# A change to a kernel

A Trainium2 kernel in raw Bass. Each change is traced through the code before it is run; then its result is given, and at the end why.

## The inputs

The reference program's inputs, by name, type and shape:

~~~text
x: float32 [16, 128, 256]
ctx_2048: float32 [16, 128, 256]
itok_BxS_0_1023: int32 [16, 128]
L0_attn_W_qkv: float32 [768, 256]
L0_attn_W_o: float32 [256, 256]
L0_xattn_W_kvc: float32 [256, 64]
L0_xattn_W_dq: float32 [256, 96]
L0_xattn_W_uq: float32 [96, 2048]
L0_xattn_W_qr: float32 [96, 1024]
L0_xattn_W_uk: float32 [64, 2048]
L0_xattn_W_kr: float32 [64, 64]
L0_xattn_W_uv: float32 [64, 2048]
L0_xattn_W_o: float32 [2048, 256]
L0_ffn_gate_w: float32 [16, 256]
L0_ffn_w_gate: float32 [16, 256, 176]
L0_ffn_w_up: float32 [16, 256, 176]
L0_ffn_w_down: float32 [16, 176, 256]
L0_ffn_sw_gate: float32 [256, 352]
L0_ffn_sw_up: float32 [256, 352]
L0_ffn_sw_down: float32 [352, 256]
~~~

## The kernel

This version passes the check below. Parts that the changes do not touch are left out, as marked.

~~~python
from contextlib import ExitStack
import numpy as np
import concourse.bass as bass
from concourse import mybir
ALU = mybir.AluOpType
ACT = mybir.ActivationFunctionType
AX = mybir.AxisListType
F32 = mybir.dt.float32
BF16 = mybir.dt.bfloat16
I32 = mybir.dt.int32
U32 = mybir.dt.uint32
P = 128
TILES, CM = 16, 256
CC = CM // P
H, HD = 16, 16
VW = 32
KVC, QC, R = 64, 96, 64
XHD = 128
LOOKBACK = 8
NEG = -1e30
E, TOPK, EI, CAP = 16, 4, 176, 128
SI = 352
SH = SI // 2
ROWW = CM + E + 1
NTOK = TILES * P
SCALE_A = HD ** -0.5
SCALE_B = float(np.float32(1.0) / np.sqrt(XHD + R).astype(np.float32))
RMS_EPS = 1.1920929e-07
LN_EPS = 1e-5
NOSLOT = 4096
D_RING = 4
def layer(nc, io, y_out):
    ctx = ExitStack()
    with ctx:
        def sb(name, shape, dt=F32):
            return ctx.enter_context(nc.sbuf_tensor(name, shape, dt))
        def sem(name):
            return ctx.enter_context(nc.semaphore(name))
        slots_dram = nc.dram_tensor("slots_dram", (E * CAP, ROWW), F32, kind="Internal").ap()
        y_dram = [nc.dram_tensor(f"y{n}_dram", (NTOK + P, CM), F32, kind="Internal").ap() for n in range(2)]
# ... lines 41 to 48 left out
        minus_half = sb("minus_half", [P, 2 * H])
# ... lines 50 to 147 left out
        e_act = sb("e_act", [P, 2, EI])
        e_mid = sb("e_mid", [P, 2, EI])
        e_midT = sb("e_midT", [EI // 2, 2, 2, P])
        e_out = sb("e_out", [P, 2, CM])
        uqT = score_b[:, 0:12, :].rearrange("p a b -> p (a b)").rearrange("p (h q) -> p h q", q=QC)
        ukT = prob_b[:, 0:8, :].rearrange("p a b -> p (a b)").rearrange("p (h q) -> p h q", q=KVC)
        uvT = prob_b[:, 8:16, :].rearrange("p a b -> p (a b)").rearrange("p (h q) -> p h q", q=KVC)
        wox_lo = prob_bT[:, :, :].rearrange("p a b -> p (a b)").rearrange("p (h o) -> p h o", o=CM)
        wox_hi = [q[:, :, :].rearrange("p a b -> p (a b)").rearrange("p (h o) -> p h o", o=CM) for q in (qq_e, qq_o)]
        empty_row = ex[:, 0, :]
        halves = [t[:, 8 * g:8 * g + 8, :].rearrange("p a b -> p (a b)")
                  for t in (score_b, prob_b, prob_bT, prob_a) for g in range(2)]
        fin_in = (halves[0:4], halves[4:8])
        fin_out = [t[:, :, :].rearrange("p a b -> p (a b)") for t in (qq_e, qq_o)] + [
            qr_cos[:, :, :].rearrange("p a b -> p (a b)"), qr_sin[:, :, :].rearrange("p a b -> p (a b)")]
        fin_mv = sb("fin_mv", [P, 4, 2])
        fin_stats = sb("fin_stats", [P, 4, 6])
        fin_var = sb("fin_var", [P, 4])
        fin_rstd = sb("fin_rstd", [P, 4])
        bank = [ctx.enter_context(nc.psum_tensor(f"bank{i}", [P, 512], F32)) for i in range(8)]
        SA, SB, SC = bank[0:4], bank[4:7], bank[7]
        const_in = sem("const_in")
        waited = sem("waited")
        wqkv_in, wlate_in = sem("wqkv_in"), sem("wlate_in")
        wqk_in, wvo_in = sem("wqk_in"), sem("wvo_in")
        zeros_out = sem("zeros_out")
        dve_setup = sem("dve_setup")
        pool_zeros = sem("pool_zeros")
        empty_in = sem("empty_in")
        wqk_psum = sem("wqk_psum")
        wqk_sb = sem("wqk_sb")
        wvo_psum = sem("wvo_psum")
        wvo_sb = sem("wvo_sb")
        xT_in, x_in_s, ctxT_in, seg_in = sem("xT_in"), sem("x_in_s"), sem("ctxT_in"), sem("seg_in")
        (chain_a_rope, chain_a_att, chain_a_norm, chain_b_latent, chain_b_mask, chain_b_max, chain_b_att,
         chain_b_norm, chain_c_top, chain_c_choose, chain_c_slot, chain_c_mid, chain_d_mid, chain_e_norm) = (
            sem(f"chain_{n}") for n in ("a_rope", "a_att", "a_norm", "b_latent", "b_mask", "b_max", "b_att",
                                        "b_norm", "c_top", "c_choose", "c_slot", "c_mid", "d_mid", "e_norm"))
        chain_a_rs, chain_a_rstd, chain_b_rstd, chain_e_rstd, chain_seen = (
            sem(f"chain_{n}") for n in ("a_rs", "a_rstd", "b_rstd", "e_rstd", "seen"))
        a_qk_psum = sem("a_qk_psum")
        a_qkv = sem("a_qkv")
# ... lines 190 to 238 left out
        c_logit = sem("c_logit")
# ... lines 240 to 243 left out
        c_slot = sem("c_slot")
# ... lines 245 to 247 left out
        c_mid = sem("c_mid")
# ... lines 249 to 263 left out
        e_var, e_rstd, e_done, final_out = sem("e_var"), sem("e_rstd"), sem("e_done"), sem("final_out")
        def at(eng, s, value):
            if not isinstance(value, int) or value > 0:
                eng.wait_ge(s, value)
        def link(eng, s, base):
            n = [0]
            def f(ins):
                n[0] += 1
                ins.then_inc(s, 1)
                eng.wait_ge(s, base + n[0])
            return f
        def two_ago(e, i, back):
            if isinstance(i, int):
                return e - 1
            return e - 1 if back <= 2 else e
        def alone(eng):
            eng.sem_inc(waited, 1)
        def earlier_pairs(i, k):
            return 2 * i + (k - 3) // 2
        def run_steps(step, eng):
            step(0, None, None)
            step(1, 0, None)
            step(2, 1, 0)
            with eng.Fori(3, TILES) as i:
                step(i, i - 1, i - 2)
            step(None, TILES - 1, TILES - 2)
            step(None, None, TILES - 1)
        def run_experts(step, eng):
            for k in range(D_RING):
                step(0, k)
            with eng.Fori(1, E // D_RING) as i:
                for k in range(D_RING):
                    step(i, k)
            for k in range(3):
                step(E // D_RING, k)
        def have(i, k, n):
            if isinstance(i, int):
                return 0 <= D_RING * i + k - n < E
            return True
        block = ctx.enter_context(nc.Block())
        @block.sync
        def _(eng):
            chunked = "(c p) n -> p c n"
            def load_xT(t):
                eng.dma_start(xT[:, :, :], io["xT"][bass.ds(t, 1), :, :].rearrange(
                    "b (c p) s -> p (b c) s", p=P)).then_inc(xT_in, 16)
            def load(dst, name, s):
                eng.dma_start(dst[:, :, :], io[name].rearrange(chunked, p=P)).then_inc(s, 16)
# ... lines 312 to 336 left out
            def load_expert(i, k):
                e = D_RING * i + k
                at(eng, d_gu_psum, e - D_RING + 1 if not isinstance(i, int) or i else 0)
                eng.dma_start(ew[:, k, :, :], io["ew"][bass.ds(e, 1), :, :].rearrange(
                    "e (c p) n -> p (e c) n", p=P)).then_inc(ew_in[k], 16)
            def load_slots(i, k):
                e = D_RING * i + k
                at(eng, d_copied, e - D_RING + 1 if not isinstance(i, int) or i else 0)
                at(eng, d_xT_psum, e - D_RING + 1 if not isinstance(i, int) or i else 0)
                eng.dma_start(ex[:, k, :], slots_dram[bass.ds(e * CAP, CAP), :]).then_inc(ex_in[k], 16)
            for k in range(D_RING):
                load_expert(0, k)
            def store_shared(t):
                eng.wait_ge(c_y, t + 1)
                eng.dma_start(y_dram[0][bass.ds(t * P, P), :], row[:, 0:CM]).then_inc(y_out_s, 16)
                eng.dma_start(y_dram[1][bass.ds(t * P, P), :], y_sb[:, :]).then_inc(y_out_s, 16)
# ... lines 353 to 382 left out
            for g in range(4):
                for n in range(2):
                    yv = y_dram[n][0:NTOK, :].rearrange(tokens, p=P, j=4)
                    eng.dma_start(fin_in[n][g], yv[g]).then_inc(yl_in[g], 16)
            for g in range(4):
                eng.wait_ge(e_done, g + 1)
                eng.dma_start(ov[g], fin_out[g]).then_inc(final_out, 16)
            eng.wait_ge(final_out, 16 * 4)
        @block.tensor
        def _(eng):
            def turn(out, in_):
                return eng.transpose(out, in_, ident[0:in_.shape[0], 0:in_.shape[0]])
# ... lines 395 to 400 left out
            def a_project_v(t):
                for c in range(CC):
                    mm = eng.matmul(SA[1][:, 0:CM], xT[:, c, :], wqkv[:, c, 2 * CM:3 * CM],
                                    start=c == 0, stop=c == CC - 1)
                mm.then_inc(a_qkv, 1)
            def a_turn(t):
                if isinstance(t, int) and t == 0:
                    eng.wait_ge(const_in, 16 * 10)
                eng.wait_ge(a_qk, t + 1)
                at(eng, a_attT, t)
                for s in range(2):
                    for g in range(4):
                        heads = qk_pad[:, H * s + 4 * g:H * s + 4 * g + 4, :].rearrange("p h d -> p (h d)")
                        mm = turn(SA[2 + s][:, P * g:P * g + P], heads)
                    mm.then_inc(a_tr, 1)
            def a_scores(t, g):
                if g == 0:
                    eng.wait_ge(a_qT, t + 1)
                    eng.wait_ge(a_kT, t + 1)
                    eng.wait_ge(a_v, t + 1)
                for j in range(4):
                    rows = slice(32 * j, 32 * j + HD)
                    mm = eng.matmul(SA[j][:, P * g:P * g + P], kT[rows, g, :], qT[rows, g, :],
                                    start=True, stop=True)
                mm.then_inc(a_score, 1)
# ... lines 426 to 432 left out
            def a_turn_raw(t):
                eng.wait_ge(a_raw, t + 1)
                for g in range(4):
                    mm = turn(SA[2][:, P * g:P * g + P], att_raw[:, g, :])
                mm.then_inc(a_raw_turned, 1)
            def a_turn_out(t):
                eng.wait_ge(a_att, t + 1)
                for c in range(CC):
                    mm = turn(SA[3][:, P * c:P * c + P], att_a[:, P * c:P * c + P])
                mm.then_inc(a_attT_psum, 1)
# ... lines 443 to 472 left out
            def b_queries(t, half):
                eng.wait_ge(b_qc, t + 1)
                for use, bk in enumerate((SB[1], SB[2], SB[0])):
# ... lines 476 to 481 left out
                    for j in range(4):
                        pair = slice(P * (4 * half + j), P * (4 * half + j) + P)
                        w = wqk[:, pair] if use == 2 else wqr[:, use, pair]
                        mm = eng.matmul(bk[:, P * j:P * j + P], w, qcT[:, :], start=True, stop=True)
                    mm.then_inc(b_q_psum, 1)
            def b_scores(t, g):
                if g % 2 == 0:
                    eng.wait_ge(b_rope, 4 * t + 2 + g)
                    eng.wait_ge(b_nope, 2 * t + 1 + g // 2)
                if g < 2:
                    eng.wait_ge(b_rot, 4 * t + 3 + g)
                elif g == 3:
                    eng.wait_ge(b_score, 4 * t + 1)
                for j in range(4):
                    h = 4 * g + j
                    qq, kk = (qq_e, kk_e) if h % 2 == 0 else (qq_o, kk_o)
                    mm = eng.matmul(SB[(1 + g) % 3][:, P * j:P * j + P], qq[:, h // 2, :], kk[:, :],
                                    start=True, stop=True)
                mm.then_inc(b_score_psum, 1)
# ... lines 501 to 508 left out
            def b_values(t, half):
                eng.wait_ge(b_pT, 4 * t + 2 + 2 * half)
                for odd in range(2):
                    heads = prob_bT[:, 8 * half + odd:8 * half + 8:2, :]
                    mm = eng.matmul(SB[half][KVC * odd:KVC * odd + KVC, :].rearrange("p (j q) -> p j q", q=P),
                                    v_b[:, :], heads, start=True, stop=True)
                mm.then_inc(b_av, 1)
            def b_out(t, half):
                eng.wait_ge(b_attT, 2 * t + half + 1)
                for j in range(4 * half, 4 * half + 4):
                    mm = eng.matmul(SB[0][:, 0:CM], att_bT[:, j, :], wvo[:, j, :],
                                    start=j == 0, stop=j == H // 2 - 1)
                if half == 1:
                    mm.then_inc(b_wo, 1)
            def c_turn(t):
                eng.wait_ge(b_x2, t + 1)
                at(eng, c_y, t)
                for c in range(CC):
                    mm = turn(SC[:, P * c:P * c + P], x2[:, P * c:P * c + P])
                mm.then_inc(c_xT_psum, 1)
            def c_router(t):
                eng.wait_ge(c_xT, t + 1)
                for c in range(CC):
                    mm = eng.matmul(SC[:, 0:E], x2T[:, c, :], wgate[:, c, :], start=c == 0, stop=c == CC - 1)
                mm.then_inc(c_logit_psum, 1)
            def c_up(t, half):
                if half == 0:
                    eng.wait_ge(c_logit, t + 1)
                else:
                    eng.wait_ge(c_mid, 2 * t + 1)
                for c in range(CC):
                    mm = eng.matmul(SC[:, 0:2 * SH], x2T[:, c, :], wsh[:, c, 2 * SH * half:2 * SH * (half + 1)],
                                    start=c == 0, stop=c == CC - 1)
                mm.then_inc(c_gu_psum, 1)
            def c_ranks(t):
                eng.wait_ge(c_chosen, t + 1)
                eng.wait_ge(c_mid, 2 * t + 2)
                eng.matmul(SC[:, 0:E], earlier[:, :], chosen_bf[:, :], start=True, stop=False)
                eng.matmul(SC[:, 0:E], ones_bf[:, :], seen_bf[:, :], start=False, stop=True).then_inc(c_rank, 1)
            def c_turn_mid(t):
                eng.wait_ge(c_slot, t + 1)
                for c in range(3):
                    n = min(P, SI - P * c)
                    mm = turn(SC[0:n, P * c:P * c + P], sh_mid[:, P * c:P * c + n])
                mm.then_inc(c_midT_psum, 1)
            def c_out(t):
                eng.wait_ge(c_midT, t + 1)
                for c in range(3):
                    n = min(P, SI - P * c)
                    mm = eng.matmul(SC[:, 0:CM], sh_midT[0:n, c, :], wshd[0:n, c, :], start=c == 0, stop=c == 2)
                mm.then_inc(c_down, 1)
            def multiply_wqk():
                eng.wait_ge(wqk_in, 16 * 2)
                for h in range(H):
                    mm = eng.matmul(bank[4 + h // 8][0:QC, KVC * (h % 8):KVC * (h % 8) + KVC], uqT[:, h, :],
                                    ukT[:, h, :], start=True, stop=True)
                    if h % 8 == 7:
                        mm.then_inc(wqk_psum, 1)
# ... lines 567 to 577 left out
            def step(a, b, c):
# ... lines 579 to 584 left out
                if b is None and c is None:
                    multiply_wqk()
                if b is not None:
                    b_latent(b)
                if c is not None:
                    c_turn(c)
                if b is not None:
                    b_queries(b, 0)
                if c is not None:
                    c_router(c)
                if b is not None:
                    b_queries(b, 1)
                    b_scores(b, 0)
                    b_scores(b, 1)
                if c is not None:
                    c_up(c, 0)
                if a is not None:
                    a_turn(a)
                if b is not None:
                    b_scores(b, 2)
                    b_scores(b, 3)
                if a is not None:
                    a_scores(a, 0)
                    a_scores(a, 1)
                if b is not None:
                    b_turn(b, 0)
                if a is not None:
                    a_scores(a, 2)
                    a_scores(a, 3)
                if b is None and c is None:
                    multiply_wvo()
                if b is not None:
                    b_turn(b, 1)
                if c is not None:
                    c_up(c, 1)
                if b is not None:
                    b_turn(b, 2)
                    b_turn(b, 3)
                if a is not None:
                    a_values(a)
                if b is not None:
                    b_values(b, 0)
                if a is not None:
                    a_turn_raw(a)
                if b is not None:
                    b_values(b, 1)
                if c is not None:
                    c_ranks(c)
                if a is not None:
                    a_turn_out(a)
                if b is not None:
                    b_out(b, 0)
                if a is not None:
                    a_out(a)
                if b is not None:
                    b_out(b, 1)
                if c is not None:
                    c_turn_mid(c)
                    c_out(c)
            eng.wait_ge(wqkv_in, 16)
            run_steps(step, eng)
            def expert(i, k):
                if have(i, k, 0):
                    e = D_RING * i + k
                    eng.wait_ge(ex_in[k], 16 * (i + 1))
                    at(eng, d_xT, two_ago(e, i, 0))
                    for c in range(CC):
                        mm = turn(bank[k % 2][:, P * c:P * c + P], ex[:, k, P * c:P * c + P])
                    mm.then_inc(d_xT_psum, 1)
                if have(i, k, 1):
                    e, s = D_RING * i + k - 1, (k - 1) % D_RING
                    eng.wait_ge(ew_in[s], 16 * (i + 1 if k >= 1 else i))
                    eng.wait_ge(d_xT, e + 1)
# ... lines 658 to 682 left out
        def _(eng):
            def a_value_copy(t):
                eng.wait_ge(a_qkv, t + 1)
                at(eng, a_av, t)
                eng.activation(v_a[:, :, 0:HD], SA[1][:, 0:CM].rearrange("p (h d) -> p h d", d=HD),
                               ACT.Copy).then_inc(a_v, 1)
            def a_q_copy(t):
                eng.wait_ge(a_tr, 2 * t + 1)
                at(eng, a_score, 4 * t)
                eng.activation(qT[:, :, :], SA[2][:, :].rearrange("p (g q) -> p g q", q=P),
                               ACT.Copy).then_inc(a_qT, 1)
            def a_k_copy(t):
                eng.wait_ge(a_tr, 2 * t + 2)
                at(eng, a_score, 4 * t)
                eng.activation(kT[:, :, :], SA[3][:, :].rearrange("p (g q) -> p g q", q=P),
                               ACT.Copy).then_inc(a_kT, 1)
            def a_raw_copy(t):
                eng.wait_ge(a_av, t + 1)
                at(eng, a_raw_turned, t)
                eng.activation(att_raw[:, :, :], SA[0][:, :].rearrange("p (g q) -> p g q", q=P),
                               ACT.Copy).then_inc(a_raw, 1)
            def a_exps(t):
                eng.wait_ge(a_score, 4 * t + 4)
                at(eng, a_av, t)
                for j in range(4):
                    eng.activation(prob_a[:, 4 * j:4 * j + 4, :], SA[j][:, :].rearrange("p (g q) -> p g q", q=P),
                                   ACT.Exp, scale=SCALE_A).then_inc(a_exp, 1)
            def a_att_copy(t):
                eng.wait_ge(a_attT_psum, t + 1)
                at(eng, a_wo, t)
                eng.activation(att_aT[:, :, :], SA[3][:, 0:CM].rearrange("p (c q) -> p c q", q=P),
                               ACT.Copy).then_inc(a_attT, 1)
# ... lines 715 to 727 left out
            def b_nope_copy(t, half):
                eng.wait_ge(b_q_psum, 6 * t + 3 * half + 3)
                at(eng, b_score_psum, 4 * t)
                src = SB[0][:, :].rearrange("p (j q) -> p j q", q=P)
                eng.activation(qq_e[0:KVC, 4 * half:4 * half + 4, :], src[0:KVC], ACT.Copy)
                eng.activation(qq_o[KVC:2 * KVC, 4 * half:4 * half + 4, :], src[KVC:2 * KVC],
                               ACT.Copy).then_inc(b_nope, 1)
            def b_exps(t, g):
                eng.wait_ge(b_score, 4 * t + g + 1)
                at(eng, b_pT_psum, 4 * t)
                for j in range(4):
                    h = 4 * g + j
                    ins = eng.activation(prob_b[:, h, :], score_b[:, h, :], ACT.Exp, bias=negmax_b[:, h:h + 1],
                                         accum_out=den_b[:, h:h + 1])
                ins.then_inc(b_prob, 1)
            def b_prob_copy(t, g):
                eng.wait_ge(b_pT_psum, 4 * t + g + 1)
                at(eng, b_av, 2 * t)
                eng.activation(prob_bT[:, 4 * g:4 * g + 4, :], SB[(2 + g) % 3][:, :].rearrange(
                    "p (j q) -> p j q", q=P), ACT.Copy).then_inc(b_pT, 1)
# ... lines 748 to 761 left out
            def c_router_exp(t):
                eng.wait_ge(c_logit, t + 1)
                eng.wait_ge(c_top, t + 1)
                eng.activation(gexp[:, :], logit[:, :], ACT.Exp, bias=neg_top[:, :],
                               accum_out=gsum[:, :]).then_inc(c_gexp, 1)
            def c_gate_exp(t, half):
                eng.wait_ge(c_gu_psum, 2 * t + half + 1)
                at(eng, c_mid, 2 * t)
                eng.activation(sh_exp[:, half, :], SC[:, 0:SH], ACT.Tanh, scale=0.5).then_inc(c_gexp2, 1)
            def c_mid_copy(t):
                eng.wait_ge(c_midT_psum, t + 1)
# ... lines 773 to 776 left out
            def copy_wqk():
                for b in range(2):
                    eng.wait_ge(wqk_psum, b + 1)
                    eng.activation(wqk[:, 512 * b:512 * b + 512], bank[4 + b][0:QC, :], ACT.Copy).then_inc(wqk_sb, 1)
# ... lines 781 to 791 left out
            def step(a, b, c):
                if b is not None:
                    b_input_copy(b)
                if a is not None:
                    a_value_copy(a)
                if b is None and c is None:
                    copy_wqk()
                if b is not None:
                    b_latent_copy(b)
                if c is not None:
                    c_input_copy(c)
                if b is not None:
                    b_nope_copy(b, 0)
                if c is not None:
                    c_router_exp(c)
                if b is not None:
                    b_nope_copy(b, 1)
                    b_exps(b, 0)
                if c is not None:
                    c_gate_exp(c, 0)
                if a is not None:
                    a_q_copy(a)
                    a_k_copy(a)
                if b is not None:
                    b_exps(b, 1)
                    b_exps(b, 2)
                    b_prob_copy(b, 0)
                    b_exps(b, 3)
                    b_prob_copy(b, 1)
                if a is not None:
                    a_exps(a)
                if b is not None:
                    b_prob_copy(b, 2)
                if c is not None:
                    c_gate_exp(c, 1)
                if b is not None:
                    b_prob_copy(b, 3)
                if b is None and c is None:
                    copy_wvo()
                if a is not None:
                    a_raw_copy(a)
                if b is not None:
                    b_att_copy(b, 0)
                    b_att_copy(b, 1)
                if a is not None:
# ... lines 837 to 846 left out
            def expert(i, k):
# ... lines 848 to 852 left out
                    eng.activation(exT[:, k % 2, :, :], bank[k % 2][:, 0:CM].rearrange("p (c q) -> p c q", q=P),
                                   ACT.Copy).then_inc(d_xT, 1)
                if have(i, k, 1):
                    e, s = D_RING * i + k - 1, (k - 1) % D_RING
                    eng.wait_ge(d_gu_psum, e + 1)
                    at(eng, d_mid, two_ago(e, i, 1 - k))
                    eng.activation(e_exp[:, s % 2, :], bank[2 + s % 2][:, 0:EI], ACT.Tanh, scale=0.5)\
                       .then_inc(d_exp, 1)
                if have(i, k, 2):
                    e, s = D_RING * i + k - 2, (k - 2) % D_RING
                    eng.wait_ge(d_midT_psum, e + 1)
                    at(eng, d_down, two_ago(e, i, 2 - k))
                    eng.activation(e_midT[:, s % 2, :, :], bank[4 + s % 2][0:EI // 2, 0:2 * P].rearrange(
                        "p (c q) -> p c q", q=P), ACT.Copy).then_inc(d_midT, 1)
            run_experts(expert, eng)
        @block.vector
        def _(eng):
            def a_rope(t):
                eng.wait_ge(a_qk_psum, t + 1)
                then = link(eng, chain_a_rope, 3 * t)
                pairs = "p (i two) -> p i two"
                eng.tensor_tensor(qk_cos[:, :], SA[0][:, :], cos_a[:, :], ALU.mult)
                src = SA[0][:, :].rearrange(pairs, two=2)
                dst = qk_sin[:, :].rearrange(pairs, two=2)
                tab = sin_a[:, :].rearrange(pairs, two=2)
                eng.tensor_tensor(dst[:, :, 0:1], src[:, :, 1:2], tab[:, :, 0:1], ALU.mult)
                then(eng.tensor_tensor(dst[:, :, 1:2], src[:, :, 0:1], tab[:, :, 1:2], ALU.mult))
                then(eng.tensor_tensor(qk_rot[:, :], qk_cos[:, :], qk_sin[:, :], ALU.add))
                then(eng.tensor_tensor(qk_sq[:, :], qk_rot[:, :], qk_rot[:, :], ALU.mult))
                at(eng, a_rs, t)
                eng.tensor_reduce(qk_ss[:, :], qk_sq[:, :].rearrange("p (i d) -> p i d", d=HD), AX.X, ALU.add)\
                   .then_inc(a_ss, 1)
            def a_scale(t):
                eng.wait_ge(a_rs, t + 1)
                at(eng, a_tr, 2 * t)
                eng.tensor_tensor(qk_pad[:, :, 0:HD], qk_rot[:, :].rearrange("p (i d) -> p i d", d=HD),
                                  qk_rs[:, :, None].to_broadcast([P, 2 * H, HD]), ALU.mult).then_inc(a_qk, 1)
            def a_normalise(t):
                eng.wait_ge(a_raw_turned, t + 1)
                then = link(eng, chain_a_att, t)
                heads = SA[2][:, :].rearrange("p (h d) -> p h d", d=VW)
                then(eng.reciprocal(rec_a[:, :, None], heads[:, :, HD:HD + 1]))
                at(eng, a_attT_psum, t)
                eng.tensor_tensor(att_a[:, :].rearrange("p (h d) -> p h d", d=HD), heads[:, :, 0:HD],
                                  rec_a[:, :, None].to_broadcast([P, H, HD]), ALU.mult).then_inc(a_att, 1)
            def norm(which, res, out, then, var_s, rstd_s, t, done_s):
                then(eng.bn_stats(stats[which][:, :], res[:, :]))
                alone(eng)
                eng.bn_aggr(mv[which][:, :], stats[which][:, :]).then_inc(var_s, 1)
                eng.wait_ge(rstd_s, t + 1)
                eng.tensor_scalar(out[:, :], res[:, :], mv[which][:, 0:1], rstd[which][:, :],
                                  ALU.subtract, ALU.mult).then_inc(done_s, 1)
            def a_residual(t):
                eng.wait_ge(a_wo, t + 1)
                eng.wait_ge(x_in_s, 16 * (t + 1))
                eng.tensor_tensor(res_a[:, :], SA[1][:, 0:CM], x_in[:, :], ALU.add).then_inc(a_res, 1)
                eng.wait_ge(a_res, t + 1)
                at(eng, b_keep, t)
                at(eng, b_in_psum, t)
                norm("a", res_a, x1, link(eng, chain_a_norm, t), a_var, a_rstd, t, a_x1)
            def b_rotate_keys(t):
                eng.wait_ge(b_qc, t + 1)
                at(eng, b_score_psum, 4 * t)
                then = link(eng, chain_b_latent, t)
                eng.tensor_tensor(kr_cos[:, :], SB[0][:, P:2 * P], cos_b[:, :], ALU.mult)
                then(eng.tensor_tensor(kr_sin[:, :], SB[0][:, 2 * P:3 * P], sin_b[:, :], ALU.mult))
                eng.tensor_tensor(kk_e[R:2 * R, :], kr_cos[R:2 * R, :], kr_sin[R:2 * R, :], ALU.add)
                eng.tensor_tensor(kk_o[0:R, :], kr_cos[0:R, :], kr_sin[0:R, :], ALU.add).then_inc(b_keys, 1)
            def b_rotate(t, half):
                at(eng, b_rope, 4 * t)
                for use, dst, tab, bk in ((0, qr_cos, cos_b, SB[1]), (1, qr_sin, sin_b, SB[2])):
                    eng.wait_ge(b_q_psum, 6 * t + 3 * half + use + 1)
                    eng.tensor_tensor(dst[:, half, :].rearrange("p (j q) -> p j q", q=P),
                                      bk[:, :].rearrange("p (j q) -> p j q", q=P),
                                      tab[:, None, :].to_broadcast([P, 4, P]), ALU.mult).then_inc(b_rot, 1)
            def b_rotate_add(t, half):
                eng.wait_ge(b_rot, 4 * t + 2 * half + 2)
                at(eng, b_score_psum, 4 * t)
                for dst, rows in ((qq_e, slice(R, 2 * R)), (qq_o, slice(0, R))):
                    eng.tensor_tensor(dst[rows, 4 * half:4 * half + 4, :].rearrange("p j q -> p (j q)"),
                                      qr_cos[rows, half, :], qr_sin[rows, half, :], ALU.add).then_inc(b_rope, 1)
            def b_window(t):
                eng.wait_ge(seg_in, 16 * (t + 1))
                at(eng, b_score, 4 * t)
                then = link(eng, chain_b_mask, 3 * t)
                then(eng.tensor_copy(seg_f[:, :], seg[:, :]))
                then(eng.tensor_scalar(mask_d[:, :], key_pos[:, :], seg_f[:, :], None, ALU.subtract))
                then(eng.tensor_scalar(mask_b[:, :], mask_d[:, :], 0.0, NEG, ALU.is_gt, ALU.mult))
                eng.tensor_scalar(mask_d[:, :], mask_d[:, :], -float(LOOKBACK), NEG, ALU.is_lt, ALU.mult)\
                   .then_inc(b_mask, 1)
                eng.wait_ge(b_mask, 2 * t + 1)
                eng.tensor_tensor(mask_b[:, :], mask_b[:, :], mask_d[:, :], ALU.add).then_inc(b_mask, 1)
                eng.wait_ge(b_mask, 2 * t + 2)
            def b_maxima(t, g):
                eng.wait_ge(b_score_psum, 4 * t + g + 1)
                at(eng, b_prob, 4 * t)
                then = link(eng, chain_b_max, 4 * t + g)
                alone(eng)
                for j in range(4):
                    h = 4 * g + j
                    ins = eng.tensor_tensor_reduce(score_b[:, h, :], SB[(1 + g) % 3][:, P * j:P * j + P],
                                                   mask_b[:, :], SCALE_B, -3.0e38, ALU.add, ALU.max,
                                                   max_b[:, h:h + 1])
                then(ins)
                eng.tensor_scalar(negmax_b[:, 4 * g:4 * g + 4], max_b[:, 4 * g:4 * g + 4], -1.0, None,
                                  ALU.mult).then_inc(b_score, 1)
            def b_weigh(t, g):
                eng.wait_ge(b_prob, 4 * t + g + 1)
                heads = slice(4 * g, 4 * g + 4)
                link(eng, chain_b_att, 4 * t + g)(eng.reciprocal(rec_b[:, heads], den_b[:, heads]))
                eng.tensor_tensor(prob_b[:, heads, :], prob_b[:, heads, :],
                                  rec_b[:, heads, None].to_broadcast([P, 4, P]), ALU.mult).then_inc(b_weights, 1)
            def b_residual(t):
                eng.wait_ge(b_wo, t + 1)
                eng.wait_ge(b_keep, t + 1)
                eng.tensor_tensor(res_b[:, :], SB[0][:, 0:CM], x1_keep[:, :], ALU.add).then_inc(b_res, 1)
                eng.wait_ge(b_res, t + 1)
                at(eng, c_row, t)
                at(eng, c_xT_psum, t)
                norm("b", res_b, x2, link(eng, chain_b_norm, t), b_var, b_rstd, t, b_x2)
            def c_logits(t):
                eng.wait_ge(c_logit_psum, t + 1)
                at(eng, c_gexp, t)
                eng.tensor_copy(logit[:, :], SC[:, 0:E]).then_inc(c_logit, 1)
                eng.wait_ge(c_logit, t + 1)
                eng.tensor_reduce(neg_top[:, :], logit[:, :], AX.X, ALU.max, negate=True).then_inc(c_top, 1)
            def c_choose(t):
                eng.wait_ge(c_gexp, t + 1)
                then = link(eng, chain_c_choose, 14 * t)
                then(eng.reciprocal(grec[:, :], gsum[:, :]))
                then(eng.tensor_scalar(gprob[:, :], gexp[:, :], grec[:, :], None, ALU.mult))
                alone(eng)
                then(eng.max(top8[:, :], gprob[:, :]))
                alone(eng)
                then(eng.max_index(top_no[:, :], top8[:, :], gprob[:, :]))
                then(eng.tensor_copy(top_nof[:, :], top_no[:, :]))
                then(eng.tensor_scalar(chosen[:, 0, :], expert_no[:, :], top_nof[:, 0:1], None, ALU.is_equal))
                for k in range(1, TOPK):
                    then(eng.scalar_tensor_tensor(chosen[:, k % 2, :], expert_no[:, :], top_nof[:, k:k + 1],
                                                  chosen[:, (k - 1) % 2, :], ALU.is_equal, ALU.add))
                mask = chosen[:, (TOPK - 1) % 2, :]
                at(eng, c_rank, t)
                eng.tensor_copy(chosen_bf[:, :], mask).then_inc(c_chosen, 1)
                then(eng.tensor_tensor(wsel[:, :], gprob[:, :], mask, ALU.mult))
                then(eng.tensor_reduce(wsum[:, 0:1], wsel[:, :], AX.X, ALU.add))
                then(eng.tensor_scalar(wsum[:, 1:2], wsum[:, 0:1], 1e-20, None, ALU.add))
                then(eng.reciprocal(wrec[:, :], wsum[:, 1:2]))
                at(eng, c_sent, 16 * TOPK * t)
                then(eng.tensor_scalar(row[:, CM:CM + E], wsel[:, :], wrec[:, :], None, ALU.mult))
                eng.tensor_scalar(row[:, ROWW - 1:ROWW].bitcast(I32), row[:, ROWW - 1:ROWW].bitcast(I32),
                                  float(P), None, ALU.add).then_inc(c_row, 1)
            def c_slots(t):
                eng.wait_ge(c_rank, t + 1)
                then = link(eng, chain_c_slot, 3 * t)
                eng.tensor_tensor(slot_u[:, :], slot_base[:, :], SC[:, 0:E], ALU.subtract)
                then(eng.scalar_tensor_tensor(slot_v[:, :], SC[:, 0:E], float(CAP), chosen[:, (TOPK - 1) % 2, :],
                                              ALU.is_lt, ALU.mult))
                eng.tensor_tensor(seen_bf[:, :], seen_bf[:, :], chosen_bf[:, :], ALU.add)
                then(eng.tensor_tensor(slot_s[:, :], slot_u[:, :], slot_v[:, :], ALU.mult))
                alone(eng)
                then(eng.max(slot8[:, :], slot_s[:, :]))
                at(eng, c_sent, 16 * TOPK * t)
                eng.tensor_scalar(slot_no[:, :], slot8[:, :], -1.0, float(NOSLOT), ALU.mult, ALU.add)\
                   .then_inc(c_slot, 1)
            def c_middle(t, half):
                eng.wait_ge(c_gexp2, 2 * t + half + 1)
                then = link(eng, chain_c_mid, 2 * t + half)
                then(eng.scalar_tensor_tensor(sh_act[:, half, :], sh_exp[:, half, :], 1.0, SC[:, 0:SH],
                                              ALU.add, ALU.mult))
                at(eng, c_midT_psum, t)
                eng.scalar_tensor_tensor(sh_mid[:, SH * half:SH * half + SH], sh_act[:, half, :], 0.5,
                                         SC[:, SH:2 * SH], ALU.mult, ALU.mult).then_inc(c_mid, 1)
            def c_result(t):
                eng.wait_ge(c_down, t + 1)
                at(eng, y_out_s, 32 * t)
                eng.tensor_copy(y_sb[:, :], SC[:, 0:CM]).then_inc(c_y, 1)
# ... lines 1029 to 1032 left out
            eng.memset(ones_bf[:, :], 1.0).then_inc(dve_setup, 1)
            eng.wait_ge(dve_setup, 4)
            eng.wait_ge(const_in, 16 * 10)
            def step(a, b, c):
                if a is not None:
                    a_rope(a)
                if b is not None:
                    b_rotate_keys(b)
                    b_window(b)
                    b_rotate(b, 0)
                if c is not None:
                    c_logits(c)
                if b is not None:
                    b_rotate_add(b, 0)
                    b_rotate(b, 1)
                    b_maxima(b, 0)
                if a is not None:
                    a_scale(a)
                if b is not None:
                    b_rotate_add(b, 1)
                    b_maxima(b, 1)
                if c is not None:
                    c_middle(c, 0)
                if b is not None:
                    b_weigh(b, 0)
                    b_maxima(b, 2)
                    b_weigh(b, 1)
                    b_maxima(b, 3)
                    b_weigh(b, 2)
                    b_weigh(b, 3)
                if c is not None:
                    c_choose(c)
                    c_middle(c, 1)
                if a is not None:
                    a_normalise(a)
                if c is not None:
                    c_slots(c)
                if a is not None:
                    a_residual(a)
                if b is not None:
                    b_residual(b)
                if c is not None:
                    c_result(c)
            run_steps(step, eng)
            def expert(i, k):
                if have(i, k, 1):
                    e, s = D_RING * i + k - 1, (k - 1) % D_RING
                    b = bank[2 + s % 2]
                    eng.wait_ge(d_exp, e + 1)
                    then = link(eng, chain_d_mid, e)
                    then(eng.scalar_tensor_tensor(e_act[:, s % 2, :], e_exp[:, s % 2, :], 1.0, b[:, 0:EI],
                                                  ALU.add, ALU.mult))
                    at(eng, d_midT_psum, two_ago(e, i, 1 - k))
                    eng.scalar_tensor_tensor(e_mid[:, s % 2, :], e_act[:, s % 2, :], 0.5, b[:, EI:2 * EI],
                                             ALU.mult, ALU.mult).then_inc(d_mid, 1)
                if have(i, k, 1):
                    e, s = D_RING * i + k - 1, (k - 1) % D_RING
# ... lines 1090 to 1092 left out
                    eng.tensor_copy(e_weight[:, s:s + 1], ex[:, s, bass.ds(e + CM, 1)]).then_inc(d_copied, 1)
                if have(i, k, 3):
                    e, s = D_RING * i + k - 3, (k - 3) % D_RING
                    eng.wait_ge(d_copied, e + 1)
                    eng.wait_ge(d_down, e + 1)
                    at(eng, d_added[s % 2], 16 * earlier_pairs(i, k))
                    eng.tensor_scalar(e_out[:, s % 2, :], bank[6 + s % 2][:, 0:CM], e_weight[:, s:s + 1],
                                      None, ALU.mult).then_inc(d_out, 1)
            run_experts(expert, eng)
            for g in range(4):
                eng.wait_ge(yl_in[g], 32)
                then = link(eng, chain_e_norm, 2 * g)
                fin = fin_in[0][g]
                then(eng.tensor_tensor(fin, fin, fin_in[1][g], ALU.add))
                for j in range(4):
                    ins = eng.bn_stats(fin_stats[:, j, :], fin[:, CM * j:CM * j + CM])
                then(ins)
                at(eng, e_done, g)
                for j in range(4):
                    ins = eng.bn_aggr(fin_mv[:, j, :], fin_stats[:, j, :])
                ins.then_inc(e_var, 1)
                eng.wait_ge(e_rstd, g + 1)
                for j in range(4):
                    ins = eng.tensor_scalar(fin_out[g][:, CM * j:CM * j + CM], fin[:, CM * j:CM * j + CM],
                                            fin_mv[:, j, 0:1], fin_rstd[:, j:j + 1], ALU.subtract, ALU.mult)
                ins.then_inc(e_done, 1)
        @block.gpsimd
        def _(eng):
            def root(var_ap, eps_tile, out, chain, base, done_s, eps, scale=None):
                alone(eng)
                if scale is None:
                    ins = eng.tensor_scalar(eps_tile, var_ap, eps, None, ALU.add)
                else:
                    ins = eng.tensor_scalar(eps_tile, var_ap, scale, eps, ALU.mult, ALU.add)
                link(eng, chain, base)(ins)
                n = eps_tile.shape[1]
                eng.tensor_tensor(out, eps_tile, minus_half[:, 0:n], ALU.pow).then_inc(done_s, 1)
            def b_copy(t):
                eng.wait_ge(a_x1, t + 1)
                at(eng, b_res, t)
                alone(eng)
                eng.tensor_copy(x1_keep[:, :], x1[:, :]).then_inc(b_keep, 1)
            def a_root(t):
                eng.wait_ge(a_ss, t + 1)
                at(eng, a_qk, t)
                root(qk_ss[:, :], qk_ms[:, :], qk_rs[:, :], chain_a_rs, t, a_rs, RMS_EPS, 1.0 / HD)
            def a_causal(t):
                for j in range(4):
                    eng.wait_ge(a_exp, 4 * t + j + 1)
                    alone(eng)
                    pj = prob_a[:, 4 * j:4 * j + 4, :]
                    eng.affine_select(out=pj, in_=pj, compare_op=ALU.is_ge, fill=zero, base=0,
                                      pattern=[[0, 4], [1, P]], channel_multiplier=-1).then_inc(a_masked, 1)
            def a_norm_root(t):
                eng.wait_ge(a_var, t + 1)
                at(eng, a_x1, t)
                root(mv["a"][:, 1:2], var_eps["a"][:, :], rstd["a"][:, :], chain_a_rstd, t, a_rstd, LN_EPS)
            def b_norm_root(t):
                eng.wait_ge(b_var, t + 1)
                at(eng, b_x2, t)
                root(mv["b"][:, 1:2], var_eps["b"][:, :], rstd["b"][:, :], chain_b_rstd, t, b_rstd, LN_EPS)
            def c_send(t):
                eng.wait_ge(c_slot, t + 1)
                eng.wait_ge(c_row, 2 * t + 2)
                if isinstance(t, int) and t == 0:
                    eng.wait_ge(zeros_out, 16 * (E + 2))
                alone(eng)
                for k in range(TOPK):
                    eng.indirect_dma_start(
                        out=slots_dram[:, :], out_offset=bass.IndirectOffsetOnAxis(ap=slot_no[:, k:k + 1], axis=0),
                        in_=row[:, :], in_offset=None, bounds_check=last_slot, oob_is_err=False)\
                       .then_inc(c_sent, 16)
            zero = eng.to_reg(0.0)
            last_slot, last_row = eng.to_reg(E * CAP - 1), eng.to_reg(NTOK + P - 1)
            eng.memset(ex[:, :, :], 0.0).then_inc(pool_zeros, 1)
            eng.memset(minus_half[:, :], -0.5).then_inc(pool_zeros, 1)
            eng.wait_ge(pool_zeros, 2)
            def step(a, b, c):
                if b is not None:
                    b_copy(b)
                if a is not None:
                    a_root(a)
                    a_causal(a)
                if c is not None:
                    c_send(c)
                if a is not None:
                    a_norm_root(a)
                if b is not None:
                    b_norm_root(b)
            run_steps(step, eng)
            def expert(i, k):
                if have(i, k, 3):
                    e, s = D_RING * i + k - 3, (k - 3) % D_RING
                    eng.wait_ge(d_out, e + 1)
                    at(eng, d_added[s % 2], 16 * earlier_pairs(i, k))
                    alone(eng)
                    eng.indirect_dma_start(
                        out=y_dram[s % 2][:, :],
                        out_offset=bass.IndirectOffsetOnAxis(ap=etok[:, s:s + 1], axis=0),
                        in_=e_out[:, s % 2, :], in_offset=None, bounds_check=last_row, oob_is_err=True,
                        compute_op=ALU.add).then_inc(d_added[s % 2], 16)
            eng.wait_ge(y_out_s, 32 * TILES)
            run_experts(expert, eng)
            for g in range(4):
                eng.wait_ge(e_var, g + 1)
                root(fin_mv[:, :, 1], fin_var[:, :], fin_rstd[:, :], chain_e_rstd, g, e_rstd, LN_EPS)
def _tables():
    pos = np.arange(P, dtype=np.float32)
    inv_a = (1.0 / np.float32(10000.0) ** (np.arange(0, HD, 2, dtype=np.float32) / np.float32(HD))).astype(np.float32)
    ang_a = np.repeat(pos[:, None] * inv_a[None, :], 2, axis=1)
    sign_a = np.tile(np.array([-1, 1], np.float32), HD // 2)
    half = R // 2
    inv_b = (1.0 / np.float32(10000.0) ** (np.arange(half, dtype=np.float32) / np.float32(half))).astype(np.float32)
    ang_b = np.tile((pos[:, None] * inv_b[None, :]).T, (4, 1))
    sign_b = np.tile(np.repeat(np.array([-1, 1], np.float32), half), 2)[:, None]
    p = np.arange(P)
    return {
        "ident": np.eye(P, dtype=np.float32),
        "cos_a": np.tile(np.cos(ang_a), (1, 2 * H)).astype(np.float32),
        "sin_a": np.tile(np.sin(ang_a) * sign_a, (1, 2 * H)).astype(np.float32),
        "cos_b": np.cos(ang_b).astype(np.float32),
        "sin_b": (np.sin(ang_b) * sign_b).astype(np.float32),
        "key_pos": np.tile(p.astype(np.float32), (P, 1)),
        "slot_base": np.tile((NOSLOT - CAP * np.arange(E)).astype(np.float32), (P, 1)),
        "expert_no": np.tile(np.arange(E, dtype=np.float32), (P, 1)),
        "earlier": (p[:, None] < p[None, :]).astype(mybir.dt.np(BF16)),
        "token_no": (p - P).astype(np.int32)[:, None],
        "empty_no": (NTOK + p).astype(np.int32)[:, None],
    }
def _layouts(i):
    T = np.ascontiguousarray
# ... lines 1224 to 1249 left out
def kernel(**inputs):
# ... lines 1251 to 1254 left out
    for name, a in {**_layouts({k: np.asarray(v) for k, v in inputs.items()}), **_tables()}.items():
        arrays[f"in_{name}"] = a
        io[name] = nc.dram_tensor(f"in_{name}", a.shape, mybir.dt.from_np(a.dtype), kind="ExternalInput").ap()
    y = nc.dram_tensor("out_y", (TILES, P, CM), F32, kind="ExternalOutput").ap()
# ... lines 1259 to 1262 left out
~~~

## The check

Each version is built for the chip and then run in the instruction-level simulator with its race detector on. The run must end, and the outputs must be finite and agree with the reference within bounds. A version can fail by a data race, a semaphore race, a deadlock, NaN or inf, wrong values, a read of memory that it has not written, or a refusal by the build. The simulator fills memory that was never written with NaN and refuses most reads of bytes that still belong to an earlier tile. The race detector takes semaphore waits and drains, with what follows from them, as order. Queue order serves between TensorE's matmuls and transposes, except in the row-tile case below; on another engine it does not order a compute instruction's write after an earlier compute instruction's read, whatever the distance. It also counts as data races, when nothing orders them, two engines on one PSUM bank and 32-partition quadrant, reads included; two matmuls from different row tiles of one tiling mode into one bank and quadrant; and two Pool instructions in which different Q7 cores both read or both write the same 16 partitions, the cores being counted from each operand's start partition. A wait on an engine's compute instruction covers its earlier compute instructions. Most reads of SBUF or PSUM bytes last written under another tensor's name are refused, padding included.

## Change 1, to the kernel above

~~~diff
--- before.py
+++ after.py
@@ -160,10 +160,12 @@
         fin_in = (halves[0:4], halves[4:8])
         fin_out = [t[:, :, :].rearrange("p a b -> p (a b)") for t in (qq_e, qq_o)] + [
             qr_cos[:, :, :].rearrange("p a b -> p (a b)"), qr_sin[:, :, :].rearrange("p a b -> p (a b)")]
-        fin_mv = sb("fin_mv", [P, 4, 2])
-        fin_stats = sb("fin_stats", [P, 4, 6])
-        fin_var = sb("fin_var", [P, 4])
-        fin_rstd = sb("fin_rstd", [P, 4])
+        fin_mv = sb("fin_mv", [P, 4, 4, 2])
+        fin_stats = sb("fin_stats", [P, 4, 4, 6])
+        fin_neg = sb("fin_neg", [P, 4, 4])
+        fin_var = sb("fin_var", [P, 4, 4])
+        fin_rstd = sb("fin_rstd", [P, 4, 4])
+        fin_bias = sb("fin_bias", [P, 4, 4])
         bank = [ctx.enter_context(nc.psum_tensor(f"bank{i}", [P, 512], F32)) for i in range(8)]
         SA, SB, SC = bank[0:4], bank[4:7], bank[7]
         const_in = sem("const_in")
@@ -533,7 +535,7 @@
                 mm.then_inc(c_logit_psum, 1)
             def c_up(t, half):
                 if half == 0:
-                    eng.wait_ge(c_logit, t + 1)
+                    eng.wait_ge(c_slot, t + 1)
                 else:
                     eng.wait_ge(c_mid, 2 * t + 1)
                 for c in range(CC):
@@ -542,11 +544,11 @@
                 mm.then_inc(c_gu_psum, 1)
             def c_ranks(t):
                 eng.wait_ge(c_chosen, t + 1)
-                eng.wait_ge(c_mid, 2 * t + 2)
+                eng.wait_ge(c_logit, t + 1)
                 eng.matmul(SC[:, 0:E], earlier[:, :], chosen_bf[:, :], start=True, stop=False)
                 eng.matmul(SC[:, 0:E], ones_bf[:, :], seen_bf[:, :], start=False, stop=True).then_inc(c_rank, 1)
             def c_turn_mid(t):
-                eng.wait_ge(c_slot, t + 1)
+                eng.wait_ge(c_mid, 2 * t + 2)
                 for c in range(3):
                     n = min(P, SI - P * c)
                     mm = turn(SC[0:n, P * c:P * c + P], sh_mid[:, P * c:P * c + n])
@@ -597,12 +599,14 @@
                     b_scores(b, 0)
                     b_scores(b, 1)
                 if c is not None:
-                    c_up(c, 0)
+                    c_ranks(c)
                 if a is not None:
                     a_turn(a)
                 if b is not None:
                     b_scores(b, 2)
                     b_scores(b, 3)
+                if c is not None:
+                    c_up(c, 0)
                 if a is not None:
                     a_scores(a, 0)
                     a_scores(a, 1)
@@ -629,7 +633,7 @@
                 if b is not None:
                     b_values(b, 1)
                 if c is not None:
-                    c_ranks(c)
+                    c_turn_mid(c)
                 if a is not None:
                     a_turn_out(a)
                 if b is not None:
@@ -639,7 +643,6 @@
                 if b is not None:
                     b_out(b, 1)
                 if c is not None:
-                    c_turn_mid(c)
                     c_out(c)
             eng.wait_ge(wqkv_in, 16)
             run_steps(step, eng)
@@ -807,8 +810,6 @@
                 if b is not None:
                     b_nope_copy(b, 1)
                     b_exps(b, 0)
-                if c is not None:
-                    c_gate_exp(c, 0)
                 if a is not None:
                     a_q_copy(a)
                     a_k_copy(a)
@@ -818,6 +819,8 @@
                     b_prob_copy(b, 0)
                     b_exps(b, 3)
                     b_prob_copy(b, 1)
+                if c is not None:
+                    c_gate_exp(c, 0)
                 if a is not None:
                     a_exps(a)
                 if b is not None:
@@ -865,6 +868,13 @@
                     eng.activation(e_midT[:, s % 2, :, :], bank[4 + s % 2][0:EI // 2, 0:2 * P].rearrange(
                         "p (c q) -> p c q", q=P), ACT.Copy).then_inc(d_midT, 1)
             run_experts(expert, eng)
+            for g in range(4):
+                eng.wait_ge(e_rstd, g + 1)
+                for j in range(4):
+                    cols = slice(CM * j, CM * j + CM)
+                    ins = eng.activation(fin_out[g][:, cols], fin_in[0][g][:, cols], ACT.Identity,
+                                         bias=fin_bias[:, g, j:j + 1], scale=fin_rstd[:, g, j:j + 1])
+                ins.then_inc(e_done, 1)
         @block.vector
         def _(eng):
             def a_rope(t):
@@ -1045,6 +1055,9 @@
                 if b is not None:
                     b_rotate_add(b, 0)
                     b_rotate(b, 1)
+                if c is not None:
+                    c_choose(c)
+                if b is not None:
                     b_maxima(b, 0)
                 if a is not None:
                     a_scale(a)
@@ -1052,22 +1065,21 @@
                     b_rotate_add(b, 1)
                     b_maxima(b, 1)
                 if c is not None:
-                    c_middle(c, 0)
+                    c_slots(c)
                 if b is not None:
                     b_weigh(b, 0)
                     b_maxima(b, 2)
                     b_weigh(b, 1)
+                if c is not None:
+                    c_middle(c, 0)
+                if b is not None:
                     b_maxima(b, 3)
                     b_weigh(b, 2)
                     b_weigh(b, 3)
                 if c is not None:
-                    c_choose(c)
                     c_middle(c, 1)
                 if a is not None:
                     a_normalise(a)
-                if c is not None:
-                    c_slots(c)
-                if a is not None:
                     a_residual(a)
                 if b is not None:
                     b_residual(b)
@@ -1105,17 +1117,11 @@
                 fin = fin_in[0][g]
                 then(eng.tensor_tensor(fin, fin, fin_in[1][g], ALU.add))
                 for j in range(4):
-                    ins = eng.bn_stats(fin_stats[:, j, :], fin[:, CM * j:CM * j + CM])
+                    ins = eng.bn_stats(fin_stats[:, g, j, :], fin[:, CM * j:CM * j + CM])
                 then(ins)
-                at(eng, e_done, g)
                 for j in range(4):
-                    ins = eng.bn_aggr(fin_mv[:, j, :], fin_stats[:, j, :])
+                    ins = eng.bn_aggr(fin_mv[:, g, j, :], fin_stats[:, g, j, :])
                 ins.then_inc(e_var, 1)
-                eng.wait_ge(e_rstd, g + 1)
-                for j in range(4):
-                    ins = eng.tensor_scalar(fin_out[g][:, CM * j:CM * j + CM], fin[:, CM * j:CM * j + CM],
-                                            fin_mv[:, j, 0:1], fin_rstd[:, j:j + 1], ALU.subtract, ALU.mult)
-                ins.then_inc(e_done, 1)
         @block.gpsimd
         def _(eng):
             def root(var_ap, eps_tile, out, chain, base, done_s, eps, scale=None):
@@ -1172,10 +1178,10 @@
                     b_copy(b)
                 if a is not None:
                     a_root(a)
+                if c is not None:
+                    c_send(c)
+                if a is not None:
                     a_causal(a)
-                if c is not None:
-                    c_send(c)
-                if a is not None:
                     a_norm_root(a)
                 if b is not None:
                     b_norm_root(b)
@@ -1195,7 +1201,11 @@
             run_experts(expert, eng)
             for g in range(4):
                 eng.wait_ge(e_var, g + 1)
-                root(fin_mv[:, :, 1], fin_var[:, :], fin_rstd[:, :], chain_e_rstd, g, e_rstd, LN_EPS)
+                then = link(eng, chain_e_rstd, 2 * g)
+                eng.tensor_scalar(fin_neg[:, g, :], fin_mv[:, g, :, 0], -1.0, None, ALU.mult)
+                then(eng.tensor_scalar(fin_var[:, g, :], fin_mv[:, g, :, 1], LN_EPS, None, ALU.add))
+                then(eng.tensor_tensor(fin_rstd[:, g, :], fin_var[:, g, :], minus_half[:, 0:4], ALU.pow))
+                eng.tensor_tensor(fin_bias[:, g, :], fin_neg[:, g, :], fin_rstd[:, g, :], ALU.mult).then_inc(e_rstd, 1)
 def _tables():
     pos = np.arange(P, dtype=np.float32)
     inv_a = (1.0 / np.float32(10000.0) ** (np.arange(0, HD, 2, dtype=np.float32) / np.float32(HD))).astype(np.float32)
~~~

### Trace

**Step 1. Hunks in order.**
- fin tiles: `fin_mv`, `fin_stats`, `fin_var` and `fin_rstd` gain a per-`g` axis; `fin_neg` and `fin_bias` are new SBUF tiles.
- `c_up`, `c_ranks`, `c_turn_mid`: waits exchanged among `c_slot`, `c_logit` and `c_mid`; bank SC.
- TensorE step: `c_ranks` goes before `a_turn`, `c_up(c, 0)` after `b_scores(b, 3)`, `c_turn_mid` before `a_turn_out`; `c_out` stays last.
- ScalarE step: `c_gate_exp(c, 0)` moves from after `b_exps(b, 0)` to after `b_prob_copy(b, 1)`.
- ScalarE tail: new Identity activations write `fin_out` and increment `e_done`.
- VectorE step: `c_choose` before `b_maxima(b, 0)`, `c_slots` after `b_maxima(b, 1)`, `c_middle(c, 0)` between `b_weigh(b, 1)` and `b_maxima(b, 3)`.
- VectorE tail: normalising `tensor_scalar` and the waits on `e_done` and `e_rstd` removed.
- GpSimd step: `c_send` before `a_causal`.
- GpSimd tail: `root` replaced by four instructions, chain base `2 * g`.

**Step 2. Does bank SC keep one user at a time?** For tile t, `c_router` writes SC, then `c_logits` copies it out and raises `c_logit`. `c_ranks` waits `c_chosen` t+1 and `c_logit` t+1, so the copy is complete before SC[:, 0:E] is rewritten. `c_slots` waits `c_rank` t+1, reads SC twice and ends with `.then_inc(c_slot, 1)`. `c_up(t, 0)` waits `c_slot` t+1, `c_up(t, 1)` waits `c_mid` 2t+1, and `c_turn_mid` waits `c_mid` 2t+2. Each overwrite follows its last printed reader. The new waits match the new order rank, slot, up, up, turn.

**Step 3. Are `seen_bf` and `chosen_bf` still ordered?** `c_slots(t)` updates `seen_bf` after waiting `c_rank` t+1, so the matmul has read it. `c_ranks(t+1)` waits `c_chosen` t+2, raised by a later VectorE instruction, and that wait covers the earlier add. `chosen_bf` is rewritten by `c_choose(t+1)` after several `then(...)` waits that cover its reader in `c_slots(t)`. The chain base `14 * t` still fits: eight to `top_nof`/`chosen` and its loop make nine, then `wsel`, two `wsum`, `wrec` and `row` make 14.

**Step 4. Does the first half of the new queue order advance?** Take the first step with both b and c, `step(2, 1, 0)`: a=2, b=1, c=0. VectorE reaches `c_choose(0)`, which waits `c_gexp` 1. ScalarE raises it in `c_router_exp(0)` from `c_logits(0)`, which is earlier on VectorE. TensorE issues `b_scores(1, 0)` and `b_scores(1, 1)`, whose `b_rope`, `b_nope` and `b_rot` needs precede `c_choose` or come from ScalarE. `c_ranks(0)` then needs `c_chosen` 1, which is available. `b_maxima(1, 0)`, `a_scale(2)` and `b_maxima(1, 1)` raise `b_score` to 5 and 6; `c_slots(0)` gets `c_rank` 1. `c_up(0, 0)` gets `c_slot` 1. No cycle up to here.

**Step 5. Does `c_middle(c, 0)` get its value at its new place?** VectorE now runs `b_weigh(b, 0)`, `b_maxima(b, 2)`, `b_weigh(b, 1)`, `c_middle(c, 0)`, `b_maxima(b, 3)`. With b=1, `b_maxima(1, 2)` raises `b_score` from 6 to 7. `c_middle(0, 0)` opens with `eng.wait_ge(c_gexp2, 2 * t + half + 1)`, that is 1. The printed increment is in `c_gate_exp`: `ACT.Tanh, scale=0.5).then_inc(c_gexp2, 1)`.

ScalarE now runs `b_exps(b, 1)`, `b_exps(b, 2)`, `b_prob_copy(b, 0)`, `b_exps(b, 3)`, `b_prob_copy(b, 1)`, `c_gate_exp(c, 0)`. The fourth of these, `b_exps(1, 3)`, opens with `eng.wait_ge(b_score, 4 * t + g + 1)` = 4 + 3 + 1 = 8. `b_score` is raised once per `b_maxima`; the eighth comes from `b_maxima(1, 3)`, and that stands behind `c_middle(0, 0)` on VectorE.

So VectorE holds at `c_gexp2` ≥ 1 while the value is 0, and ScalarE holds at `b_score` ≥ 8 while the value is 7. The Trainium skill's PSUM page states that ScalarE and VectorE queues are strict FIFO, so neither later instruction can pass its blocked predecessor.

**Step 6. Could anything else break that cycle?** In the old order `c_gate_exp(c, 0)` came after `b_exps(b, 0)` and so needed no `b_maxima(b, 3)`. The new ScalarE place puts it behind `b_exps(b, 3)`. Each tile's waits use 4 per tile for `b_score` and 2 per tile for `c_gexp2`, which the four `b_maxima` and two `c_gate_exp` calls fill exactly, so no spare increment appears. The steps `step(0, None, None)` and `step(1, 0, None)` have c None and skip `c_middle`; they run, leaving `b_score` at 4. `step(2, 1, 0)` is therefore the first to block, before the `Fori`.

**Step 7. The moved GpSimd and TensorE calls.** `c_send(0)` needs `c_slot` 1 and `c_row` 2. Its VectorE increments come before the block; the other `c_row` producer is in left-out lines. `c_turn_mid` needs `c_mid` 2, produced later on VectorE than the blocked point. Neither adds an earlier failure.

**Step 8. The final norm.** The value is rstd·x + (−mean·rstd), equal to the removed subtract-and-multiply. On GpSimd the second `tensor_scalar` is waited for, which covers `fin_neg`; the pow is waited for before `fin_bias`; base `2 * g` matches two links. `fin_bias` and `fin_rstd` are written before `e_rstd`, which ScalarE awaits. Per-`g` slices replace the removed `e_done` and `e_rstd` waits on VectorE. Bias and scale as [P, 1] operands are legal for an activation per the Trainium skill's ScalarE page. This tail is sound as printed, though it is reached only after the blocked step. SBUF growth is about 600 bytes per partition.

**Step 9. Weighing.** One fault stands: the wait cycle of step 5, certain on every schedule because it depends only on two in-order queues and printed counts. No race or bad value was found ahead of it. The forecast is that the run stops in `step(2, 1, 0)` with VectorE at `c_gexp2` and ScalarE at `b_score`, the other engines piling up behind them.

Verdict before the run: it deadlocks (chance of passing: 2 in 100).

### Result

The version deadlocked.

~~~text
DeadlockException: Deadlock detected!
simulate(): machine quiescent with 15 timeline(s) still parked — deadlock:
  Core 0: ACT waits for DVE, DVE waits for ACT.
  The program has branches, so an instruction said to be still to come may never run.
  Core 0: ACT is stuck at I-1468 (EventSemaphore, just before kernel.py:743): b_score (Sem172) is 7 and must be >= 8. DVE I-2204 (TensorScalarPtr, kernel.py:967) would add 1, but comes 11 instructions after I-2193, where DVE is stuck; 8 more instructions would add to it.
  Core 0: DVE is stuck at I-2193 (TensorScalarPtr, kernel.py:1030): c_gexp2 (Sem196) is 0 and must be >= 1. ACT I-1477 (Activation, kernel.py:773) would add 1, but comes 7 instructions after I-1468, where ACT is stuck; 7 more instructions would add to it.
  Core 0: PL is stuck at I-3074 (EventSemaphore, just before kernel.py:1150): a_exp (Sem147) is 8 and must be >= 9. ACT I-1480 (Activation, kernel.py:711) would add 1, but comes 9 instructions after I-1468, where ACT is stuck; 7 more instructions would add to it.
  Core 0: PE is stuck at I-674 (Matmult, kernel.py:542): c_mid (Sem197) is 0 and must be >= 1. DVE I-2195 (TensorScalarPtr, kernel.py:1033) would add 1, but c
~~~

## Trying a fix

Step 5 found this fault. In the message, ACT holds in `b_exps(1, 3)` with `b_score` 7 of 8, and DVE holds in `c_middle(0, 0)` with `c_gexp2` 0 of 1. The repair must put `c_gate_exp(c, 0)` ahead of `b_exps(b, 3)`; before `b_prob_copy(b, 0)` it rests on printed waits alone.

~~~diff
--- before.py
+++ after.py
@@ -817,9 +817,10 @@
                     b_exps(b, 1)
                     b_exps(b, 2)
+                if c is not None:
+                    c_gate_exp(c, 0)
+                if b is not None:
                     b_prob_copy(b, 0)
                     b_exps(b, 3)
                     b_prob_copy(b, 1)
-                if c is not None:
-                    c_gate_exp(c, 0)
                 if a is not None:
                     a_exps(a)
~~~

`c_gate_exp(0, 0)` now follows `b_exps(1, 2)`, whose `b_score` 7 precedes `c_middle(0, 0)`. It needs `c_up(0, 0)`, which needs `c_slot` 1 and the earlier TensorE calls; all come before the blocked point. Then `b_maxima(1, 3)` releases `b_exps(1, 3)`. No count or tile changes. The risk is a second fault in later calls or the final norm, which the deadlock hid; the printed waits show none. Chance of passing: 88 in 100.

The patched version passed the check.

The pass confirms the new place of `c_gate_exp(c, 0)` and shows no second fault in the later calls or the final norm; the patched version was not run on a chip. The patch cures the cycle. It gives up the place after `b_prob_copy(b, 1)`, but the call still stands later than before the change. Moving `c_middle(c, 0)` behind `b_maxima(b, 3)` on VectorE is another place to mend, so the "must" in the try is too strict; it was not run. The try also did not rest on printed waits alone: earlier TensorE calls, `b_queries` among them, have left-out lines. The message covers that point, since TensorE is held at `c_mid` ≥ 1, the wait of `c_up(0, 1)`, and so had already passed `c_up(0, 0)`.

## Why change 1 failed

The deciding rule is that an in-order engine held at an unmet semaphore count cannot reach a later increment. It comes from the code and from the Trainium skill's PSUM page, which calls the ScalarE and VectorE queues strict FIFO. Before the change, `c_gate_exp(c, 0)` stood right after `b_exps(b, 0)`, so it needed only the first of the tile's four `b_maxima`.

A chip would hang as well, since neither semaphore can be raised while both engines hold. Not run.

The trace in hindsight. The forecast of the trace was right, and by the real cause; step 5 decided it.

Step 3 is false in "eight to `top_nof`/`chosen` and its loop make nine": five links through `top_nof`, one for `chosen[:, 0, :]` and three in the loop make nine, and five later ones make its 14.

Step 7 holds: the printed VectorE increments that `c_send(0)` needs, in `c_choose(0)` and `c_slots(0)`, come before `c_middle(0, 0)`, and the other `c_row` producer is indeed not printed. The message bears it out: GpSimd is parked at `a_exp` ≥ 9, the first wait of `a_causal(2)`, which now follows `c_send(0)`.

The deadlock left step 8 untested, and of step 2 the part from `c_up(t, 1)` on. The patched version keeps those lines and passed, which agrees with both.

To carry over. When a change moves calls on in-order engines, write the new queues side by side and check that no wait's increment stands behind an instruction that itself waits, directly or through another engine, for something behind the first wait.
